# A change to a kernel

A Trainium2 kernel in Tile. Each change is traced through the code before it is run; then its result is given, and at the end why.

## The inputs

From the reference program:

~~~python
kernel_name = 'mk_decoder_postln_d2_seqx_r4_07ccd0'
~~~

The reference program's inputs, by name, type and shape:

~~~text
x: float32 [16, 128, 256]
ctx_1024: float32 [16, 128, 256]
mask_Bx1x1xS2_if1: int32 [16, 1, 1, 128]
L0_attn_c_attn_w: float32 [768, 256]
L0_attn_c_attn_b: float32 [768]
L0_attn_q2l_w: float32 [32, 16]
L0_attn_q2l_b: float32 [32]
L0_attn_kv2l_w: float32 [32, 16]
L0_attn_kv2l_b: float32 [32]
L0_attn_l2o_w: float32 [16, 32]
L0_attn_l2o_b: float32 [16]
L0_attn_wqk_w: float32 [32, 32]
L0_attn_wqk_b: float32 [32]
L0_attn_cproj_w: float32 [256, 256]
L0_attn_cproj_b: float32 [256]
L0_xattn_Wq: float32 [256, 256]
L0_xattn_bq: float32 [256]
L0_xattn_Wk: float32 [256, 256]
L0_xattn_bk: float32 [256]
L0_xattn_Wv: float32 [256, 256]
L0_xattn_bv: float32 [256]
L0_xattn_ln_gamma: float32 [256]
L0_xattn_ln_beta: float32 [256]
L0_ffn_w_gate: float32 [704, 256]
L0_ffn_w_up: float32 [704, 256]
L0_ffn_w_down: float32 [256, 704]
L1_attn_w_attn: float32 [512, 256]
L1_attn_b_attn: float32 [512]
L1_attn_w_k2: float32 [256, 256]
L1_attn_b_k2: float32 [256]
L1_attn_w_proj: float32 [256, 256]
L1_attn_b_proj: float32 [256]
L1_xattn_Wq: float32 [256, 256]
L1_xattn_bq: float32 [256]
L1_xattn_Wk: float32 [256, 256]
L1_xattn_bk: float32 [256]
L1_xattn_Wv: float32 [256, 256]
L1_xattn_bv: float32 [256]
L1_xattn_Wo: float32 [256, 256]
L1_xattn_bo: float32 [256]
L1_xattn_W1: float32 [256, 1024]
L1_xattn_b1: float32 [1024]
L1_xattn_W2: float32 [1024, 256]
L1_xattn_b2: float32 [256]
L1_xattn_g1: float32 [256]
L1_xattn_be1: float32 [256]
L1_xattn_g2: float32 [256]
L1_xattn_be2: float32 [256]
L1_ffn_weight: float32 [256, 256]
L1_ffn_bias: float32 [256]
~~~

## The kernel

This version passes the check below. Parts that the changes do not touch are left out, as marked.

~~~python
from contextlib import ExitStack
import concourse.bass as bass
import concourse.tile as tile
from concourse import mybir
from concourse._compat import with_exitstack
F32 = mybir.dt.float32
BF16 = mybir.dt.bfloat16
I32 = mybir.dt.int32
U32 = mybir.dt.uint32
AF = mybir.ActivationFunctionType
ALU = mybir.AluOpType
AX = mybir.AxisListType
B, T, D, H, HD, LAT = 16, 128, 256, 16, 16, 32
P = 128
NS = 6
W3 = 3 * 4
VW = HD + 1
FF = 704
NFC = 6
HID = 1024
EPS = 1e-5
COLS = [
    ("qkv", 6), ("x0q", 2), ("a1q", 4), ("a1k", 4), ("a1k2", 4), ("x1q", 4), ("x1k", 4), ("b1", 8),
# ... lines 24 to 30 left out
BIASES = [
    ("qkv", 0, 0, 512), ("x0q", 0, 128, 256), ("a1qk", 0, 256, 512), ("a1k2", 0, 384, 256), ("x1q", 2, 384, 256),
# ... lines 33 to 38 left out
    at, out = 0, {}
# ... lines 40 to 45 left out
ARRAYS = [
    ("xT", (P, 2, B * T)), ("x", (B, T, D)), ("ctxT", (P, 2, B * T)), ("mask", (1, B * T)),
# ... lines 48 to 51 left out
    ("w_x0q", (P, 2, D)), ("w_x0kv", (P, 2, 2 * D)),
# ... lines 53 to 58 left out
class Clock:
    def __init__(self):
        self.free = dict(PE=0.0, V=0.0, S=0.0, GP=0.0, Q=1.0)
# ... lines 62 to 67 stand in the diff
        return max((self.wrote.get(self.key(i), ("", 0.0))[1] + 0.06 for i in ins), default=0.0) - begin
    @staticmethod
    def key(ap):
        t = getattr(ap, "tensor", None)
        return getattr(t, "name", None) if t is not None else getattr(ap, "name", None)
    def run(self, eng, out, ins, cost, after=0.0):
        at = self.free[eng]
        k = self.key(out)
        for by, when in (self.wrote.get(k, (eng, 0.0)), self.read.get(k, (eng, 0.0))):
            at = max(at, when + 0.06 if by != eng else 0.0)
        for i in ins:
            by, when = self.wrote.get(self.key(i), (eng, 0.0))
            at = max(at, when + 0.06 if by != eng or eng == "GP" else 0.0)
        end = at + cost
        self.free[eng] = end
        for i in ins:
            self.read[self.key(i)] = max((eng, end), self.read.get(self.key(i), (eng, 0.0)), key=lambda t: t[1])
        self.wrote[k] = (eng, end + after)
        self.last = max(self.last, end + after)
# ... lines 87 to 92 stand in the diff
    n = 1
    for s in ap.shape[1:]:
        n *= s
    return n
class Timed:
    def __init__(self, clock, name, engine):
        self._c, self._n, self._e = clock, name, engine
        self.engine = engine.engine
        self.filler = None
    def fill(self, out, ins):
        bank = self._c.fresh.pop(Clock.key(out), None)
        if bank is None or self.filler is None:
# ... lines 105 to 107 left out
        for _ in range(int(0.7 * self._c.wait(out, ins) / cost)):
            self._c.run("PE", bank, (), cost, 0.17)
            self._e.matmul(bank, lhsT=lhsT, rhs=rhs, start=True, stop=True)
    def _cost(self, op, out, ins, silu=False):
# ... lines 112 to 126 left out
        if self._n == "S":
            cost = 0.175 + n * 0.00081 + 0.09 * columns
            if op == "activation":
                table = "silu" if silu else "exp"
# ... lines 131 to 134 left out
        if self._n == "V":
            if op == "reciprocal":
                return 0.16 + n * 0.0062, 0.0
            if any("ps" in str(Clock.key(i)) for i in ins) or op in ("tensor_reduce", "bn_stats"):
# ... lines 139 to 147 left out
    def __getattr__(self, op):
        f = getattr(self._e, op)
        def call(*args, **kw):
# ... lines 151 to 154 left out
            self._c.run(self._n, aps[0], aps[1:], cost, after)
# ... lines 156 to 158 left out
def decoder_kernel(ctx: ExitStack, tc: tile.TileContext, a: dict, out: bass.AP):
    nc = tc.nc
    clock = Clock()
    V, S, PE, GP = (
        Timed(clock, n, e) for n, e in (("V", nc.vector), ("S", nc.scalar), ("PE", nc.tensor), ("GP", nc.gpsimd))
    )
    const = ctx.enter_context(tc.tile_pool(name="const", bufs=1))
    own = ctx.enter_context(tc.tile_pool(name="own", bufs=1))
    wk = ctx.enter_context(tc.tile_pool(name="wk", bufs=2))
    sm = ctx.enter_context(tc.tile_pool(name="sm", bufs=4))
    ps_s = ctx.enter_context(tc.tile_pool(name="ps_s", bufs=1, space=bass.MemoryType.PSUM))
    ps_p = ctx.enter_context(tc.tile_pool(name="ps_p", bufs=4, space=bass.MemoryType.PSUM))
    turns = {}
    def turn(name, n):
# ... lines 173 to 183 stand in the diff
        return t
    def mine(s, tag, shape, name, dtype=F32):
        return ring(own, f"{tag}{s}", 1, shape, dtype, name)
    w = {}
    def load(name, queue, shape=None, src=None):
        w[name] = const.tile(list(shape or a[name].shape), F32, tag=name, name=name)
        queue.dma_start(out=w[name], in_=a[name] if src is None else src)
        clock.load(w[name], 4 * _cols(w[name]))
    def load_heads(name, at=0, n=H, queue=nc.sync):
        if name not in w:
            w[name] = const.tile([P, 2, a[name].shape[2] // 2], F32, tag=name, name=name)
        src = a[name][:, :, 32 * at : 32 * (at + n)].rearrange("p k (h d) -> p k h d", d=32)
        for kc in range(2):
            queue.dma_start(
                out=w[name][:, kc, HD * at : HD * (at + n)].rearrange("p (h d) -> p h d", d=HD),
                in_=src[:, kc, :, :HD],
            )
            clock.load(w[name], 4 * HD * n, True)
    incoming = {}
    def load_input(b):
        s = b % NS
        t = mine(s, f"x{turn(f'x{s}', 2)}_", [P, 2, P], f"xT_in_{b}")
        nc.sync.dma_start(out=t, in_=a["xT"][:, :, b * T : (b + 1) * T])
        if b < 3:
            clock.load(t, 8 * P)
        else:
            arrives(t)
        incoming[b] = t
    def arrives(t):
        clock.wrote[clock.key(t)] = ("Q", max(clock.free["PE"], clock.free["Q"]) + 2.5)
    def raw(pool, tag, shape, src, queue, **kw):
        t = pool.tile(list(shape), F32, tag=tag, name=f"raw_{tag}", **kw)
        queue.dma_start(out=t, in_=src)
        clock.load(t, 4 * _cols(t))
        return t
    ctx.enter_context(tc.manual_schedule(engines={PE.engine, V.engine, S.engine, GP.engine, nc.sync.engine}))
# ... lines 220 to 226 left out
    raw_v = raw(wk, "e", (P, 2, D), a["w_qkv"][:, :, 2 * D :], nc.scalar, bufs=4)
    brow = own.tile([P, NB - 896], F32, tag="A3", name="brow")
    GP.memset(brow, 0.0)
# ... lines 230 to 234 left out
    clock.load(brow, 4 * 512 * 12 // P, True)
    raw_l2o = raw(own, "C3", (P, 4 * VW), a["w_l2o"], nc.sync)
    load_input(1)
    raws = {"w_gate": [], "w_up": []}
    for name, at, tag, n in (
        ("w_gate", 0, "e", 2), ("w_gate", 2, "A", 2), ("w_gate", 4, "B", 2),
        ("w_up", 0, "C", 2), ("w_up", 2, "D", 2), ("w_up", 4, "t2", 2),
    ):
        src = a[name][:, at : at + n, :]
        if tag in ("e", "t2"):
            t = raw(wk, tag, (P, n, D), src, nc.sync, bufs=4 if tag == "e" else 3)
        else:
            t = raw(own, f"{tag}{NS - 1}", (P, n, D), src, nc.sync)
# ... lines 248 to 251 left out
    for name in ("w_x0kv", "w_x0q", "blk"):
# ... lines 253 to 258 left out
        at = ROW[name]
        return rows[:, at.start - NADD : at.stop - NADD]
    ident = const.tile([P, P], F32, tag="ident", name="ident")
    GP.memset(ident, 0.0)
    GP.affine_select(
        out=ident, in_=ident, compare_op=ALU.not_equal, fill=1.0, base=0, pattern=[[-1, P]], channel_multiplier=1
    )
    unit = const.tile([P, 32], F32, tag="unit", name="unit")
    V.tensor_reduce(unit, ident.rearrange("p (r i) -> p i r", i=32), AX.X, ALU.add)
# ... lines 268 to 278 left out
    for i, name in enumerate(starts):
        if i % 2 == 0:
            pair = own.tile([P, 2, P], F32, tag=("v", "y", "yT", "x0_", "x1_")[i // 2] + str(NS - 1), name="wide")
        wides[name] = pair[:, i % 2, :]
    def widen(name):
        at = starts[name]
        columns = cols[:, at : at + 8 : 2] if isinstance(name, tuple) else cols[:, at : at + 4]
        GP.tensor_copy(
# ... lines 287 to 290 left out
    GP.memset(ones3, 1.0)
    ident_b = const.tile([P, P], BF16, tag="ident_b", name="ident_b")
    GP.tensor_copy(ident_b, ident)
    wqk_b = const.tile([P, 1], F32, tag="wqk_b", name="wqk_b")
    GP.tensor_scalar(wqk_b, col("wqk"), LAT**-0.5, None, ALU.mult)
    causal = const.tile([P, 5, 64], BF16, tag="causal", name="causal")
    for i in range(0, 5, 2):
        n = min(2, 5 - i)
        cm = wk.tile([P, 2, 64], F32, tag="bd", name="cm", bufs=1)
        GP.memset(cm, 0.0)
        GP.affine_select(
# ... lines 302 to 304 left out
        GP.tensor_copy(causal[:, i : i + n, :], cm[:, :n, :])
    causal = causal.rearrange("p a b -> p (a b)")
    maxima = [const.tile([P, 4, 32], BF16, tag=f"maxima{i}", name=f"maxima{i}") for i in range(2)]
    for t in maxima:
        GP.memset(t, 0.0)
    spare = list(maxima)
    half = const.tile([P, 1], F32, tag="half", name="half")
    GP.memset(half, -0.5)
    pick = const.tile([P, 4], BF16, tag="pick", name="pick")
    pick_f = const.tile([P, 4], F32, tag="pick_f", name="pick_f")
    V.tensor_reduce(pick_f, unit[:, :W3].rearrange("p (i c) -> p c i", c=4), AX.X, ALU.add)
# ... lines 316 to 318 left out
    for i, term in ((1, -1753088.0), (2, -2560.0)):
        V.scalar_tensor_tensor(terms, unit[:, i : i + 1], term, terms, ALU.mult, ALU.add)
    parity, parity_half = (const.tile([P, 2], F32, tag=n, name=n) for n in ("parity", "parity_half"))
    for o in range(2):
        V.tensor_reduce(
            parity[:, o : o + 1], ident.rearrange("p (g o d) -> p o g d", o=2, d=HD)[:, o], AX.XY, ALU.add
        )
    dense = [const.tile([P, P], F32, tag=f"dense{o}", name=f"dense{o}") for o in range(2)]
    for o, t in enumerate(dense):
        GP.memset(t, 0.0)
        GP.tensor_copy(
            t[:, 64 * o : 64 * o + 64].rearrange("p (r d) -> p r d", d=HD),
            ident.rearrange("p (r d) -> p r d", d=32)[:, :, :HD],
# ... lines 332 to 335 left out
    GP.memset(strict, 1.0)
    GP.affine_select(
        out=strict, in_=strict, compare_op=ALU.is_gt, fill=0.0, base=0, pattern=[[1, P]], channel_multiplier=-1
    )
    GP.tensor_scalar(parity_half, parity, 0.5, None, ALU.mult)
    rows = const.tile([P, NROW - NADD], F32, tag="rows", name="rows")
    nc.gpsimd.dma_start(out=rows, in_=a["rows"][:, NADD:].partition_broadcast(P))
    clock.load(rows, 4 * (NROW - NADD))
    l2o = own.tile([P, H * VW], F32, tag="B3", name="l2o")
    nc.gpsimd.dma_start(out=l2o, in_=a["rows"][:, ROW["l2o"]].partition_broadcast(P))
    clock.load(l2o, 4 * H * VW)
    def psum(pool, tag, shape, name, dtype=F32):
        t = ring(pool, tag, 4, [P, 512], F32, "ps_" + name)
        clock.fresh[Clock.key(t)] = t[:, :]
# ... lines 350 to 358 left out
            v = v.rearrange("p (a b c) -> p a b c", b=shape[1], c=shape[2])
        return v
    def bank(shape, name, dtype=F32):
# ... lines 362 to 369 stand in the diff
            t = work("silu", 1, [P, n], "term", BF16)
            S.copy(t, left)
            to = dst if i == 1 else work("fC", 1, [P, n], "left")
            V.scalar_tensor_tensor(to, t, later[:, i : i + 1], left, ALU.mult, ALU.add)
            left = to
    bts = [
        (at, const.tile([P, n], BF16, tag=f"bt{at}", name=f"bt{at}"))
        for at, n in ((0, P), (P, 3 * P), (4 * P, 3 * P), (7 * P, NB - 7 * P))
    ]
    def bt(at, n):
        first, t = [i for i in bts if i[0] <= at][-1]
        return t[:, at - first : at - first + n]
    def bias_block(p, name, spread):
# ... lines 383 to 385 left out
        else:
            PE.matmul(p, lhsT=wides[name], rhs=ident, start=True, stop=True)
    def bias_blocks(*blocks):
        at, n = blocks[0][0], len(blocks)
        p = bank((n, P), f"bias_{at}")
        for i, (_, name, spread) in enumerate(blocks):
            bias_block(p[:, i, :], name, spread)
        t = work("t2", 3, [P, n * P], f"bias_{at}")
        S.copy(t, p)
        three_terms(bt(at, n * P), t, n * P)
    bias_blocks((0, "qkv", False))
    PE.filler = (ident_b, ones3.unsqueeze(1).to_broadcast([P, 4, P]))
    place = {name: (g, c, n) for name, g, c, n in BIASES}
    three_terms(bt(896, NB - 896), brow, NB - 896)
    g, c, n = place["a1p"]
    twice = bt(c, n)[32 * g : 32 * g + 32, :]
    GP.tensor_scalar(twice, twice, 2.0, None, ALU.mult)
    bl = const.tile([P, H * VW], BF16, tag="bl", name="bl")
    def bias_row(p, name, waits=()):
        PE.fill(p, waits)
        if name == "l2o":
            g, src = 0, bl
        else:
            g, c, n = place[name]
# ... lines 410 to 446 stand in the diff
        PE.matmul(p, lhsT=bt(c, P), rhs=sel[:, g : g + n // P, :], start=True, stop=False)
        for c in range(p.shape[1]):
            for kc in range(2):
                PE.matmul(
                    p[:, c, :], lhsT=weight[:, kc, c * P : (c + 1) * P], rhs=rhs[:, kc, :], start=False,
                    stop=(kc == 1 and c == p.shape[1] - 1),
                )
# ... lines 454 to 458 left out
    def by_groups(ss, lhsT, rhs, start, stop):
        for c in range(4):
            for r in range(4):
                PE.matmul(ss[:, r, c, :], lhsT=lhsT(r, c), rhs=rhs(r, c), start=start, stop=stop and c == 3)
    def quad(name):
        t = ring(ps_s, "s", 1, [P, 4, 512], F32, "ps_" + name)
        clock.fresh[Clock.key(t)] = t[:, 0, :]
        return t.rearrange("p r (c n) -> p r c n", n=P)
    def by_parity(dst, p):
        for o in range(2):
            S.activation(dst[:, 2 * o : 2 * o + 2, :], p, AF.Identity, scale=parity[:, o : o + 1])
    def attention(b, s, q, k, v, masked, name):
# ... lines 471 to 473 left out
        def begin(ss, transposed_):
            for g in range(4 if masked is None else 0):
                for r in range(4):
                    at = 96 + 32 * (r - g)
                    PE.matmul(
                        ss[rs[g], r, :, :], lhsT=ident_b[rs[r], rs[r]],
                        rhs=causal[rs[r], at : at + P].unsqueeze(1).to_broadcast([32, 4, P]), start=True, stop=False,
                    )
            for r in range(4):
                if masked is not None:
                    m = masked[32 * r : 32 * r + 3, :]
                    o = ones3[32 * r : 32 * r + 3, :]
                    PE.matmul(
                        ss[:, r], lhsT=m if transposed_ else o,
                        rhs=(o if transposed_ else m).unsqueeze(1).to_broadcast([3, 4, P]), start=True, stop=False,
                    )
        yield "PE", "quad", "mx", q, k
# ... lines 491 to 510 stand in the diff
        st = quad(f"st_{name}")
        if masked is not None:
            begin(st, True)
        w3 = [slice(32 * r, 32 * r + W3) for r in range(4)]
        PE.fill(st, [mT])
        for c in range(4):
            for r in range(4):
                PE.matmul(st[:, r, c, :], lhsT=k[rs[r], c, :], rhs=q[rs[r], c % nq, :], start=masked is None, stop=False)
            for r in range(4):
                PE.matmul(
# ... lines 521 to 537 stand in the diff
                h = 8 * (c % 2) + 2 * r + c // 2 if pairs else 8 * (r // 2) + 2 * c + r % 2
                PE.matmul(
                    yp[32 * c : 32 * c + 32, r if pairs else 2 * (r % 2) + r // 2, :], lhsT=v[:, h * VW : h * VW + 32], rhs=e[r][:, c, :],
# ... lines 541 to 552 stand in the diff
        y = mine(s, "y", [P, D], f"y_{name}")
        V.tensor_tensor(
            y.rearrange("p (b i d) -> p b i d" if pairs else "p (i b d) -> p b i d", b=2, d=HD), t[:, :, :, :HD],
            ri.to_broadcast([P, 2, 8, HD]), ALU.mult,
        )
        return y
    def with_bias(b, s, name, tag):
        t = mine(s, tag, [P, D], f"xb_{name}_{b}")
# ... lines 561 to 574 stand in the diff
    def to_grid(dst, src, n, size, top, least, magic, low, name):
# ... lines 576 to 606 stand in the diff
    def fp4(dst, src, width, name):
        yield from to_grid(dst, src, width // 16, 16, 6.0, 1e-12, 1.5 * 2.0**22, 1.0 - 2.0**-23, name)
    def fp6(dst, src, width, name):
        yield from to_grid(dst, src, width // 32, 32, 7.5, 1e-30, 1.5 * 2.0**20, None, name)
    wv = const.tile([P, 2, H * VW], F32, tag="wv", name="wv")
    def fold_values():
        yield "PE", "p"
        t = bank((4, P), "fold_t")
# ... lines 615 to 626 stand in the diff
        PE.matmul(p, lhsT=kT, rhs=raw_l2o, start=True, stop=True)
        m = own.tile([P, 8 * VW], F32, tag="A4", name="fold_md")
# ... lines 629 to 635 stand in the diff
                PE.matmul(
                    p[:, oc * 8 * VW : (oc + 1) * 8 * VW], lhsT=vT[:, 2 * kc + oc, :], rhs=m, start=True, stop=True
                )
            S.copy(wv[:, kc, :], p)
        p = bank((H * VW,), "fold_b")
        for oc in range(2):
            PE.matmul(
                p[:, oc * 8 * VW : (oc + 1) * 8 * VW], lhsT=col("qkv", 4 + oc).to_broadcast([P, P]), rhs=m,
                start=True, stop=False,
            )
            for i in range(2):
                at = (2 * oc + i) * 4 * VW
                PE.matmul(
                    p[:, at : at + 4 * VW], lhsT=col("kv2l").to_broadcast([P, P]), rhs=raw_l2o, start=False, stop=(i == 1)
                )
        V.tensor_tensor(l2o, p, l2o, ALU.add)
        three_terms(bl, l2o, H * VW)
        release("wv", [bl, wv])
    def later_biases():
        for blocks in (
# ... lines 656 to 662 stand in the diff
        v = mine(s, "v", [P, H * VW + HD], f"v_{name}")
        GP.memset(v[:, H * VW :], 0.0)
        return v
    def l0_attn(b, s):
        if b not in incoming:
            load_input(b)
        xT = incoming[b]
        xs[b] = new_x(b, s, "in")
        nc.sync.dma_start(out=xs[b], in_=a["x"][b])
        yield "PE", "p", xT
# ... lines 673 to 678 stand in the diff
        q = mine(s, "B", [P, 4, P], f"q0_{b}")
        k = mine(s, "C", [P, 4, P], f"k0_{b}")
        rot = mine(s, "D", [P, 4, P], f"rot_{b}")
        yield "PE", "quad", qk
        ps = quad(f"lat_{b}")
        PE.fill(ps, [qk])
        parts = [(x + y, x, y, 2 * j) for j, x in enumerate(("q2l", "kv2l")) for y in ("", "_p")]
        for i, (name, _, _, at) in enumerate(parts):
            for c in range(2):
                for r in range(4):
                    PE.matmul(
                        ps[64 * c : 64 * c + 64, r, i, :],
                        lhsT=w["w_" + name][32 * r : 32 * r + 32, 64 * (r % 2) : 64 * (r % 2) + 64],
# ... lines 692 to 708 stand in the diff
        yield "PE", "bt", y
        yT = yield from features(y, s, f"a0_{b}")
        h = yield from out_proj(yT, w["w_cproj"], "cproj", xs[b], s, f"a0_{b}")
        xs[b] = new_x(b, s, "a0")
        yield from layernorm(xs[b], h, f"a0_{b}")
    def context(b, s, name):
        t = mine(s, "ctx", [P, 2, P], f"ctx_{name}_{b}")
        nc.sync.dma_start(out=t, in_=a["ctxT"][:, :, b * T : (b + 1) * T])
        arrives(t)
        return t
    def l0_xattn(b, s, ctx_):
        yield "PE", "p", ctx_
# ... lines 721 to 745 stand in the diff
        z = mine(s, "C", [P, D], f"z_x0_{b}")
        yield from layernorm_affine(z, h, "x0g", xb, f"x0i_{b}")
        xs[b] = new_x(b, s, "x0")
        yield from layernorm(xs[b], z, f"x0_{b}")
    gu = const.tile([P, 2, 2, FF], F32, tag="gu", name="gu")
    down = const.tile([P, NFC, D], F32, tag="down", name="qw_down")
    wf = const.tile([P, 2, D], F32, tag="qw_f1", name="qw_f1")
    def quantised_weights():
        yield ("V",)
        downs = []
        for which, name in enumerate(("w_gate", "w_up")):
            for t, i, j in raws[name]:
                q = t[:, i : i + 2, :].rearrange("p j d -> p (j d)")
                yield from fp4(q, q, 2 * D, f"{name}_{j}")
                yield "PE", "p"
                p = bank((4, P), f"wt_{name}_{j}")
                for jj in range(2):
# ... lines 763 to 774 stand in the diff
                downs.append((which, at // P, n, q))
        for j, f0, n, q in downs:
            yield from fp4(q, q, n, f"down_{j}_{f0}")
            yield "PE", "p"
            t = bank((3, P), f"wt_down_{j}_{f0}")
# ... lines 780 to 800 stand in the diff
        yield from fp4(q, xs[b], D, f"x_{b}")
        qT = yield from features(q, s, f"xq_{b}")
        h = mine(s, "A", [P, FF], f"hh_{b}")
        w2 = FF // 2
        for j in range(2):
            cs = slice(j * w2, (j + 1) * w2)
            yield "PE", "p2", qT
            pg, pu = (bank((w2,), f"{n}_{b}_{j}") for n in ("pg", "pu"))
# ... lines 809 to 825 stand in the diff
        p = bank((D,), f"dn_{b}")
# ... lines 827 to 832 stand in the diff
        yield from layernorm(xs[b], r, f"f0_{b}")
    def l1_attn(b, s):
        xT = yield from features(xs[b], s, f"x1a_{b}")
        sc = HD**-0.5
        q = mine(s, "B", [P, 2, P], f"a1q_{b}")
        k = mine(s, "C", [P, 4, P], f"a1k_{b}")
        qa = mine(s, "A", [P, 2, P], f"a1qa_{b}")
        ka = mine(s, "D", [P, 4, P], f"a1ka_{b}")
# ... lines 841 to 853 stand in the diff
                ALU.mult, ALU.add,
            )
        v = values(s, f"a1_{b}")
        v3 = v[:, : H * VW].rearrange("p (h d) -> p h d", d=VW)
        GP.memset(v3[:, :, HD : HD + 1], 1.0)
        GP.tensor_copy(v3[:, :, :HD], xs[b].rearrange("p (h d) -> p h d", d=HD))
# ... lines 860 to 883 stand in the diff
        )
        m = [pair[r // 2][:, r % 2] for r in range(4)]
        yield "PE", "p", er, *pair
        p = bank((2, P), f"yt_{b}")
        PE.fill(p, m)
        for i in range(2):
            PE.matmul(p[:, i, :], lhsT=y[:, i * P : (i + 1) * P], rhs=ident, start=(i == 0), stop=False)
        for i in range(2):
            for o in range(2):
                for j in range(4):
                    PE.matmul(
                        p[32 * j : 32 * j + 32, i, :],
                        lhsT=er[: P - 1, 4 * i + j, 2 * o : 2 * o + 2, :].rearrange("p o d -> p (o d)"),
# ... lines 897 to 930 stand in the diff
        h = yield from out_proj(yT, w["w_x1o"], "x1o", xs[b], s, f"x1_{b}")
        t = mine(s, "C", [P, D], f"x1_{b}")
        yield from layernorm_affine(t, h, "g1", row("be1"), f"x1i_{b}")
        tT = yield from features(t, s, f"x1t_{b}")
# ... lines 935 to 943 stand in the diff
        p = bank((D,), f"ff2_{b}")
# ... lines 945 to 950 stand in the diff
        yield from layernorm_affine(z, h, "g2", xb, f"x1j_{b}")
        xs[b] = new_x(b, s, "x1")
        yield from layernorm(xs[b], z, f"x1_{b}")
    def l1_ffn(b, s):
        yield "V", xs[b]
        if b + NS < B:
            load_input(b + NS)
        q = mine(s, "y", [P, D], f"f1q_{b}")
        yield from fp6(q, xs[b], D, f"f1_{b}")
        qT = yield from features(q, s, f"f1_{b}")
        h = yield from out_proj(qT, wf, "f1", xs[b], s, f"f1_{b}")
        y = mine(s, "y", [P, D], f"out_{b}")
        yield from layernorm(y, h, f"f1_{b}")
        nc.sync.dma_start(out=out[b], in_=y)
    def stages(b, s):
        ctx_ = context(b, s, "")
        yield from l0_attn(b, s)
        yield from l0_xattn(b, s, ctx_)
        yield from l0_ffn(b, s)
        yield from l1_attn(b, s)
# ... lines 971 to 977 stand in the diff
        if name == "place":
            name = f"place{NS - 1}"
# ... lines 980 to 987 stand in the diff
            at = max([at] + (tiles or [self.ready]))
# ... lines 989 to 1011 stand in the diff
    for name in ("w_x1q", "w_x1k"):
# ... lines 1013 to 1026 stand in the diff
def _arrays(i):
    import numpy as np
    f = np.float32
# ... lines 1030 to 1058 left out
    x1q = heads32(X1["bq"]).reshape(4, P).T.copy()
    x1q[HD::32] = HD**0.5
    cols = {
# ... lines 1062 to 1065 left out
        "x0q": X0["bq"].reshape(2, P).T,
# ... lines 1067 to 1083 left out
    out = {
        "xT": split(i["x"].reshape(-1, D).T), "x": i["x"], "ctxT": split(i["ctx_1024"].reshape(-1, D).T),
        "mask": i["mask_Bx1x1xS2_if1"].reshape(1, -1),
        "cols": np.concatenate([cols[n] for n, _ in COLS], 1),
        "rows": np.concatenate([rows[n] for n, _ in ROWS])[None, :],
# ... lines 1089 to 1093 left out
        "w_x0q": split(X0["Wq"].T), "w_x0kv": split(np.concatenate([X0["Wk"], X0["Wv"]], 0).T),
# ... lines 1095 to 1122 left out
~~~

## The check

Each version is built for the chip and then run in the instruction-level simulator with its race detector on. The run must end, and the outputs must be finite and agree with the reference within bounds. A version can fail by a data race, a semaphore race, a deadlock, NaN or inf, wrong values, a read of memory that it has not written, or a refusal by the build. The simulator fills memory that was never written with NaN and refuses most reads of bytes that still belong to an earlier tile. Tile gives a tile its slot at its first write; tiles of one tag take their slots in the order in which the code first writes them, while other ready work may be reordered; a deadlock over slots is found when the kernel is built.

## Change 1, to the kernel above

~~~diff
--- before.py
+++ after.py
@@ -62,6 +62,7 @@
         self.wrote, self.read = {}, {}
         self.mode = self.table = None
         self.last = 0.0
+        self.kept = set()
         self.fresh = {}
     def wait(self, out, ins):
         begin = max(self.free["PE"], self.read.get(self.key(out), ("", 0.0))[1] + 0.06)
@@ -87,6 +88,8 @@
     def load(self, out, size, small=False):
         self.free["Q"] += size * P / (0.28e6 if not small else 0.1e6)
         self.wrote[self.key(out)] = ("Q", self.free["Q"] + 2.0)
+    def ends(self, ap):
+        return float("inf") if self.key(ap) in self.kept else self.done(ap)
     def done(self, ap):
         return max(t.get(self.key(ap), ("", 0.0))[1] for t in (self.wrote, self.read))
 def _cols(ap):
@@ -173,11 +176,16 @@
         turns[name] = turns.get(name, -1) + 1
         return turns[name] % n
     rings = {}
+    size = {}
+    opened = []
     def ring(pool, tag, bufs, shape, dtype, name):
         t = pool.tile(shape, dtype, tag=tag, name=name, bufs=bufs)
         held = rings.setdefault(tag, [])
+        size[tag] = bufs
+        opened.append(t)
+        clock.kept.add(clock.key(t))
         if len(held) >= bufs:
-            old = min(held, key=clock.done)
+            old = min(held, key=clock.ends)
             held.remove(old)
             clock.read[Clock.key(t)] = ("", clock.done(old))
         held.append(t)
@@ -362,8 +370,9 @@
         return psum(ps_p, "p", shape, name, dtype)
     def work(tag, bufs, shape, name, dtype=F32):
         return ring(wk, tag, bufs, shape, dtype, name)
-    def small(n, tag, name, bufs=4):
-        return ring(sm, tag, bufs, [P, n], F32, name)
+    now = []
+    def small(n, tag, name):
+        return ring(sm, f"{tag}{now[-1].s}", 1, [P, n], F32, name)
     def three_terms(dst, src, n):
         left = src
         for i in range(2):
@@ -410,37 +419,39 @@
             src = bt(c, n)
         PE.matmul(p, lhsT=sel[:, g, :], rhs=src, start=True, stop=False)
     def moments(h, name):
+        yield "V", h
         st = small(6, "bnst", f"st_{name}")
         V.bn_stats(st, h)
         mv = small(2, "bnmv", f"mv_{name}")
         V.bn_aggr(mv, st)
-        ve = small(1, "ve", f"ve_{name}")
-        GP.tensor_scalar(ve, mv[:, 1:2], EPS, None, ALU.add)
-        r = small(1, "rstd", f"rstd_{name}")
-        GP.tensor_tensor(r, ve, half, ALU.pow)
-        return mv[:, 0:1], r
+        yield "GP", mv
+        t = small(3, "rstd", f"rstd_{name}")
+        GP.tensor_scalar(t[:, 0:1], mv[:, 1:2], EPS, None, ALU.add)
+        r = t[:, 1:2]
+        GP.tensor_tensor(r, t[:, 0:1], half, ALU.pow)
+        return mv[:, 0:1], r, t[:, 2:3]
     def layernorm(dst, h, name):
-        m, r = moments(h, name)
-        mr = small(1, "mr_", f"mr_{name}")
+        m, r, mr = yield from moments(h, name)
         GP.tensor_scalar(mr, m, r, -1.0, ALU.mult, ALU.mult)
-        yield "S", mr
+        yield "S", mr, h
         S.activation(dst, h, AF.Identity, bias=mr, scale=r)
     def layernorm_affine(dst, h, g, shift, name):
-        m, r = moments(h, name)
+        m, r, _ = yield from moments(h, name)
+        yield "V", m
         V.scalar_tensor_tensor(h, h, m, row(g), ALU.subtract, ALU.mult)
-        yield "V", r, shift
+        yield "V", r, shift, h
         V.scalar_tensor_tensor(dst, h, r, shift, ALU.mult, ALU.add)
     xs = {}
     def new_x(b, s, name):
         k = turn(f"x{s}", 2)
         return mine(s, f"x{k}_", [P, D], f"x_{name}_{b}")
     def transposed(src, n_chunks, dst, name):
-        for c0 in range(0, n_chunks, 4):
-            n = min(4, n_chunks - c0)
-            t = bank((n, P), f"tr_{name}_{c0}")
-            for i in range(n):
-                PE.transpose(t[:, i, :], src[:, (c0 + i) * P : (c0 + i + 1) * P], ident)
-            S.copy(dst[:, c0 : c0 + n, :], t)
+        yield "PE", "p", src
+        t = bank((n_chunks, P), f"tr_{name}")
+        for i in range(n_chunks):
+            PE.transpose(t[:, i, :], src[:, i * P : (i + 1) * P], ident)
+        yield "S", t
+        S.copy(dst, t)
     def project(p, weight, rhs, bias):
         PE.fill(p, [rhs])
         g, c, n = place[bias]
@@ -491,20 +502,22 @@
         ss = quad(f"s_{name}")
         begin(ss, False)
         by_groups(ss, lambda r, c: q[rs[r], c % nq, :], lambda r, c: k[rs[r], c, :], False, True)
+        yield "V", ss
         nm = small(16, "nm", f"nm_{name}")
         V.tensor_reduce(nm, ss.rearrange("p r c n -> p (r c) n"), AX.X, ALU.max, negate=True)
         nm = nm.rearrange("p (r c) -> p r c", c=4)
         mx = spare.pop(0)
-        left = [small(16, "left", f"left{i}_{name}").rearrange("p (r c) -> p r c", c=4) for i in range(2)]
+        left = small(16, "left", f"left_{name}").rearrange("p (r c) -> p r c", c=4)
         V.tensor_copy(mx[:, :, 0:4], nm)
-        V.tensor_tensor(left[0], nm, mx[:, :, 0:4], ALU.subtract)
-        V.tensor_copy(mx[:, :, 4:8], left[0])
-        V.tensor_tensor(mx[:, :, 8:12], left[0], mx[:, :, 4:8], ALU.subtract)
+        V.tensor_tensor(left, nm, mx[:, :, 0:4], ALU.subtract)
+        V.tensor_copy(mx[:, :, 4:8], left)
+        V.tensor_tensor(mx[:, :, 8:12], left, mx[:, :, 4:8], ALU.subtract)
         yield "PE", "p", mx
         t = bank((P,), f"tm_{name}", BF16)
         PE.transpose(t, mx.rearrange("p r c -> p (r c)"), ident_b)
         release("mx", [mx])
         spare.append(mx)
+        yield "S", "mT", t
         mT = work("mT", 2, [P, P], f"mT_{name}", BF16)
         S.copy(mT, t)
         yield "PE", "quad", "e", mT
@@ -521,17 +534,18 @@
                     st[:, r, c, :], lhsT=pick[w3[r], c : c + 1].to_broadcast([W3, P]), rhs=mT[w3[r], :],
                     start=False, stop=masked is None or c == 3,
                 )
-        pair = []
+        pair = [work("e", 4, [P, 2, 4, P], f"e_{name}_{i}") for i in range(2)]
         for i in range(2):
-            pair.append(work("e", 4, [P, 2, 4, P], f"e_{name}_{i}"))
+            yield "S", st, *pair
             S.activation(pair[i], st[:, 2 * i : 2 * i + 2], AF.Exp)
             if masked is None:
+                yield "GP", pair[i], pair[1], *([st] if i == 0 else [])
                 GP.affine_select(
                     out=pair[i], in_=pair[i], compare_op=ALU.is_ge, fill=0.0, base=0, pattern=[[0, 8], [1, P]],
                     channel_multiplier=-1,
                 )
         e = [pair[r // 2][:, r % 2] for r in range(4)]
-        yield "PE", "p", pair[1], v
+        yield "PE", "p", *pair, v
         yp = bank((4, P), f"yp_{name}")
         for r in range(4):
             for c in range(4):
@@ -541,12 +555,14 @@
                     start=True, stop=True,
                 )
         release("e", pair)
+        yield "S", "t2", yp
         ys = work("t2", 3, [P, 4, P], f"ys_{name}")
         S.copy(ys, yp)
         yield "PE", "p", ys
         t = bank((4 * P,), f"ty_{name}")
         for c in range(4):
             PE.transpose(t[:, c * P : (c + 1) * P], ys[:, c, :], ident)
+        yield "V", t
         t = t.rearrange("p (i b d) -> p b i d" if pairs else "p (b i d) -> p b i d", b=2, d=32)
         ri = small(16, "ri", f"ri_{name}").rearrange("p (b i d) -> p b i d", b=2, d=1)
         V.reciprocal(ri, t[:, :, :, HD : HD + 1])
@@ -561,14 +577,14 @@
         GP.tensor_tensor(t, xs[b], row(name), ALU.add)
         return t
     def features(y, s, name):
-        yield "PE", "p", y
         yT = mine(s, "yT", [P, 2, P], f"yT_{name}")
-        transposed(y, 2, yT, name)
+        yield from transposed(y, 2, yT, name)
         return yT
     def out_proj(yT, weight, bias, residual, s, name):
         yield "PE", "p", yT
         p = bank((D,), f"op_{name}")
         product(p, yT, weight, bias)
+        yield "V", p
         h = mine(s, "yT", [P, D], f"h_{name}")
         V.tensor_tensor(h, p, residual, ALU.add)
         return h
@@ -576,31 +592,31 @@
         width = n * size
         lock = "fC" if width > D else "fc"
         yield "V", lock, src
+        st = work(lock, 1, [P, width], f"fc_{name}")
         s3 = src.rearrange("p (n s) -> p n s", s=size)
-        am, sc, rc = (small(n, k, f"{k}_{name}", 2) for k in ("am", "sc", "rc"))
+        am, sc, rc = (ring(sm, k + lock, 1, [P, n], F32, f"{k}_{name}") for k in ("am", "sc", "rc"))
         V.tensor_reduce(am, s3, AX.X, ALU.max, apply_absolute_value=True)
         V.tensor_scalar(sc, am, 1.0 / top, least, ALU.mult, ALU.max)
         V.reciprocal(rc, sc)
         if low is not None:
             V.tensor_scalar(rc, rc, low, None, ALU.mult)
+        yield "V", rc, sc, st
         xn = dst
         x3 = xn.rearrange("p (n s) -> p n s", s=size)
-        yield "V", rc
         V.tensor_tensor(x3, s3, rc.unsqueeze(2).to_broadcast([P, n, size]), ALU.mult)
-        yield "V", xn
-        st = work(lock, 1, [P, width], f"fc_{name}")
+        yield "V", xn, sc, st
         V.tensor_scalar(st.bitcast(U32), xn.bitcast(U32), 0x7F800000, None, ALU.bitwise_and)
         V.tensor_scalar(st, st, 1.0, magic, ALU.max, ALU.mult)
         if low is None:
+            yield "S", "silu", xn, st, sc
             ab = work("silu", 1, [P, width], f"ft_{name}")
             S.activation(ab, xn, AF.Abs)
+            yield "V", ab, st, sc
             V.scalar_tensor_tensor(xn, ab, -(2.0**-23), xn, ALU.mult, ALU.add)
-        yield "V", xn, st
+        yield "V", xn, st, sc
         V.tensor_tensor(xn, xn, st, ALU.add)
-        yield "V", xn
         V.tensor_tensor(xn, xn, st, ALU.subtract)
-        release(lock, [st])
-        yield "V", xn
+        yield "V", xn, sc, st
         V.tensor_tensor(
             dst.rearrange("p (n s) -> p n s", s=size), x3, sc.unsqueeze(2).to_broadcast([P, n, size]), ALU.mult
         )
@@ -615,12 +631,13 @@
         for kc in range(2):
             for oc in range(2):
                 PE.transpose(t[:, 2 * kc + oc, :], raw_v[:, kc, oc * P : (oc + 1) * P], ident)
+        yield "S", t
         vT = own.tile([P, 4, P], F32, tag="B4", name="fold_vT")
         S.copy(vT, t)
         yield "PE", "p"
         t = bank((P,), "fold_k")
         PE.transpose(t, w["w_kv2l"], ident)
-        kT = work("fc", 1, [P, P], "fold_kT")
+        kT = own.tile([P, P], F32, tag="D4", name="fold_kT")
         S.copy(kT, t)
         yield "PE", "p"
         p = bank((4 * VW,), "fold_m")
@@ -629,7 +646,7 @@
         GP.memset(m, 0.0)
         S.copy(m[:64, : 4 * VW], p[:64, :])
         S.copy(m[64:, 4 * VW :], p[64:, :])
-        yield "PE", "p2"
+        yield "PE", "p2", "fC", "silu"
         for kc in range(2):
             p = bank((H * VW,), f"fold_w{kc}")
             for oc in range(2):
@@ -656,7 +673,7 @@
             ((128, "x0q", False), (256, "a1q", True), (384, "a1k2", True)),
             ((512, "x1k", True), (640, "b1", False), (768, "b1b", False)),
         ):
-            yield "PE", "p"
+            yield "PE", "p", "t2", "fC", "silu"
             bias_blocks(*blocks)
         release("bt", [t for _, t in bts])
     def values(s, name):
@@ -673,6 +690,7 @@
         p = bank((4, P), f"qk_{b}")
         project(p, w["w_qkv"], xT, "qkv")
         qk = mine(s, "A", [P, 4, P], f"qk_{b}")
+        yield "S", p
         S.copy(qk, p)
         cos = w["cosT"].unsqueeze(1).to_broadcast([P, 4, P])
         sin = w["sinT"].unsqueeze(1).to_broadcast([P, 4, P])
@@ -692,17 +710,21 @@
                         rhs=qk[32 * r : 32 * r + 32, at + c, :], start=True, stop=True,
                     )
         for j, dst in ((0, rot), (2, k)):
+            yield "V", "t22", ps
             ro = [work("t2", 3, [P, 4, P], f"rope{i}_{j}_{b}") for i in range(2)]
             for i, tab in enumerate((cos, sin)):
                 V.scalar_tensor_tensor(ro[i], ps[:, :, j + i, :], col(parts[j + i][0]), tab, ALU.add, ALU.mult)
+            yield "GP", *ro, *([ps] if j == 0 else [])
             GP.tensor_tensor(dst, ro[0], ro[1], ALU.add)
         yield "PE", "p", rot
         p = bank((4, P), f"qfk_{b}")
         PE.matmul(p, lhsT=w["w_wqk"], rhs=rot, start=True, stop=True)
+        yield "S", p
         S.activation(q, p, AF.Identity, bias=wqk_b, scale=LAT**-0.5)
         yield "PE", "p", "wv", xT
         p = bank((H * VW,), f"v0_{b}")
         product(p, xT, wv, "l2o")
+        yield "S", p
         v = values(s, f"a0_{b}")
         S.copy(v[:, : H * VW], p)
         y = yield from attention(b, s, q, k, v, None, f"a0_{b}")
@@ -721,25 +743,29 @@
         p = bank((2 * D,), f"x0kv_{b}")
         product(p, ctx_, w["w_x0kv"], "x0kv")
         kv = mine(s, "A", [P, 2 * D], f"kv_{b}")
+        yield "S", p
         S.copy(kv, p)
         xT = yield from features(xs[b], s, f"x0_{b}")
-        yield "PE", "p", kv, xT
+        yield "PE", "p2", kv, xT
         p2 = bank((2, P), f"x0m_{b}")
         for c in range(2):
             PE.matmul(
                 p2[:, c, :], lhsT=kv[:, c * P : (c + 1) * P], rhs=kv[:, D + c * P : D + (c + 1) * P],
                 start=True, stop=True,
             )
+        p = bank((2, P), f"x0q_{b}")
+        project(p, w["w_x0q"], xT, "x0q")
+        yield "S", p, p2
+        qT = mine(s, "B", [P, 2, P], f"x0q_{b}")
+        S.copy(qT, p)
+        yield "V", "bd", p2
         bd = work("bd", 1, [P, 2, P], f"bd_{b}")
         V.tensor_tensor(bd, p2, w["blk"].unsqueeze(1).to_broadcast([P, 2, P]), ALU.mult)
-        p = bank((2, P), f"x0q_{b}")
-        project(p, w["w_x0q"], xT, "x0q")
-        qT = mine(s, "B", [P, 2, P], f"x0q_{b}")
-        S.copy(qT, p)
         yield "PE", "p", bd, qT
         p3 = bank((2, P), f"x0a_{b}")
         for c in range(2):
             PE.matmul(p3[:, c, :], lhsT=qT[:, c, :], rhs=bd[:, c, :], start=True, stop=True)
+        yield "V", p3
         h = mine(s, "yT", [P, D], f"h_x0_{b}")
         V.tensor_tensor(h, p3.rearrange("p a b -> p (a b)"), xs[b], ALU.add)
         xb = with_bias(b, s, "x0b", "y")
@@ -763,12 +789,12 @@
                     for kc in range(2):
                         PE.transpose(p[:, 2 * kc + jj, :], q[:, jj * D + kc * P : jj * D + (kc + 1) * P], ident)
                 n = min(2 * P, FF - j * P)
+                yield "S", p
                 for kc in range(2):
                     S.copy(
                         gu[:, which, kc, j * P : j * P + n],
                         p[:, 2 * kc : 2 * kc + 2, :].rearrange("p j n -> p (j n)")[:, :n],
                     )
-                yield ("V",)
             for at, n in ((0, 384), (384, 320)):
                 q = mine(NS - 1, "ABCD"[len(downs)], [P, n], f"raw_down_{which}_{at}")
                 nc.sync.dma_start(out=q, in_=a["w_down"][:, which, at : at + n])
@@ -780,21 +806,22 @@
             for f in range(3):
                 m = min(P, n - f * P)
                 PE.transpose(t[:m, f, :], q[:, f * P : f * P + m], ident)
+            yield "S", t
             if f0 == 0:
                 S.copy(down[:, 0:3, j * P : (j + 1) * P], t)
             else:
                 S.copy(down[:, 3:5, j * P : (j + 1) * P], t[:, 0:2, :])
                 S.copy(down[:64, 5, j * P : (j + 1) * P], t[:64, 2, :])
-            yield ("V",)
         release("gu", [gu, down])
         release("place", [gu])
         for j in range(2):
+            yield "V", "t2"
             q = work("t2", 3, [P, D], f"raw_f1_{j}")
             nc.sync.dma_start(out=q, in_=a["w_f1"][:, j, :])
-            yield ("V",)
+            arrives(q)
+            yield "V", q
             yield from fp6(q, q, D, f"wf1_{j}")
-            yield "PE", "p"
-            transposed(q, 2, wf[:, :, j * P : (j + 1) * P], f"wf1_{j}")
+            yield from transposed(q, 2, wf[:, :, j * P : (j + 1) * P], f"wf1_{j}")
     def l0_ffn(b, s):
         yield "V", "gu", xs[b]
         q = mine(s, "y", [P, D], f"xq_{b}")
@@ -809,17 +836,20 @@
             for which, p in enumerate((pg, pu)):
                 for kc in range(2):
                     PE.matmul(p, lhsT=qT[:, kc, :], rhs=gu[:, which, kc, cs], start=(kc == 0), stop=(kc == 1))
+            yield "S", "silu", pg, pu
             si = work("silu", 1, [P, w2], f"silu_{b}_{j}")
             S.activation(si, pg, AF.Silu)
+            yield "V", si, pu
             V.tensor_tensor(h[:, cs], si, pu, ALU.mult)
         yield from fp4(h, h, FF, f"h_{b}")
-        yield "PE", "p2", h
         hT = [mine(s, "B", [P, 4, P], f"hT0_{b}"), mine(s, "C", [P, 2, P], f"hT1_{b}")]
-        transposed(h, 4, hT[0], f"hq_{b}")
+        yield from transposed(h, 4, hT[0], f"hq_{b}")
+        yield "PE", "p"
         t = bank((2, P), f"tr_hq_{b}_5")
         for f in (4, 5):
             n = min(P, FF - f * P)
             PE.transpose(t[:n, f - 4, :], h[:, f * P : f * P + n], ident)
+        yield "S", t
         S.copy(hT[1][:, 0, :], t[:, 0, :])
         S.copy(hT[1][:64, 1, :], t[:64, 1, :])
         yield "PE", "p", *hT
@@ -827,6 +857,7 @@
         for f in range(NFC):
             n = min(P, FF - f * P)
             PE.matmul(p, lhsT=hT[f // 4][:n, f % 4, :], rhs=down[:n, f, :], start=(f == 0), stop=(f == NFC - 1))
+        yield "V", p
         r = mine(s, "yT", [P, D], f"h_f0_{b}")
         V.tensor_tensor(r, p, xs[b], ALU.add)
         xs[b] = new_x(b, s, "f0")
@@ -841,13 +872,17 @@
         yield "PE", "p", xT
         p = bank((4, P), f"a1qk_{b}")
         project(p, w["w_a1qk"], xT, "a1qk")
+        yield "S", p
         S.activation(q, p[:, 0:2, :], AF.Identity, scale=sc)
+        by_parity(k, p[:, 2:4, :])
+        yield "V", q
         V.scalar_tensor_tensor(qa, q, 0.02, q, ALU.mult, ALU.min)
-        by_parity(k, p[:, 2:4, :])
         yield "PE", "p", xT
         p = bank((2, P), f"a1k2_{b}")
         project(p, w["w_a1k2"], xT, "a1k2")
+        yield "S", p
         S.activation(ka[:, 2:4, :], p, AF.Tanh, scale=sc * 0.01)
+        yield "GP", ka
         for o in range(2):
             GP.tensor_scalar(
                 ka[:, 2 * o : 2 * o + 2, :], ka[:, 2:4, :], parity_half[:, o : o + 1], parity_half[:, o : o + 1],
@@ -860,24 +895,28 @@
         ahead = mine(s, "yT", [P, D], f"ahead_{b}")
         nc.sync.dma_start(out=ahead[: P - 1, :], in_=xs[b][1:P, :])
         y = yield from attention(b, s, q, k, v, None, f"a1_{b}")
-        yield "PE", "quad", "e", ka, qa
+        yield "V", y
         er = mine(s, "C", [P, 8, 4, HD], f"er_{b}")
         GP.memset(er[:, :, 1:3, :], 0.0)
         V.tensor_tensor(
             er[: P - 1, :, 0:4:3, :], ahead[: P - 1, :].rearrange("p (n o d) -> p n o d", o=2, d=HD),
             y[: P - 1, :].rearrange("p (n o d) -> p n o d", o=2, d=HD), ALU.subtract,
         )
+        yield "PE", "quad", "e", ka, qa
         ss = quad(f"ma_{b}")
         rs = [slice(32 * r, 32 * r + 32) for r in range(4)]
         for c in range(4):
             for r in range(4):
                 PE.matmul(ss[:, r, c, :], lhsT=ka[rs[r], c, :], rhs=qa[rs[r], c % 2, :], start=True, stop=True)
         pair = [work("e", 4, [P, 2, 4, P], f"maT_{b}_{i}") for i in range(2)]
+        yield "V", ss, *pair
         V.tensor_tensor(
             pair[0].rearrange("p r c n -> p (r c) n"), ss[:, 0:2].rearrange("p r c n -> p (r c) n"),
             strict.unsqueeze(1).to_broadcast([P, 8, P]), ALU.mult,
         )
+        yield "S", ss, *pair
         S.copy(pair[1], ss[:, 2:4])
+        yield "GP", *pair
         GP.affine_select(
             out=pair[1], in_=pair[1], compare_op=ALU.is_gt, fill=0.0, base=0, pattern=[[0, 8], [1, P]],
             channel_multiplier=-1,
@@ -897,34 +936,42 @@
                         rhs=m[j][: P - 1, 2 * o + i, :], start=False, stop=(i == 1 and o == 1),
                     )
         release("e", pair)
+        yield "S", p
         yT = mine(s, "yT", [P, 2, P], f"yT_a1_{b}")
         S.copy(yT, p)
         h = yield from out_proj(yT, w["w_a1p"], "a1p", xs[b], s, f"a1_{b}")
         xs[b] = new_x(b, s, "a1")
         yield from layernorm(xs[b], h, f"a1_{b}")
     def l1_xattn(b, s, ctx_):
+        yield "V", "mi"
         mi = work("mi", 2, [P, P], f"mi_{b}", I32)
         nc.sync.dma_start(out=mi, in_=a["mask"][:, b * T : (b + 1) * T].partition_broadcast(P))
         q = mine(s, "B", [P, 2, P], f"x1q_{b}")
         k = mine(s, "C", [P, 4, P], f"x1k_{b}")
-        yield "PE", "p", ctx_
+        arrives(mi)
+        yield "V", "mb", mi
         mb = work("mb", 2, [P, P], f"mb_{b}")
         V.tensor_scalar(mb, mi, 0.0, None, ALU.not_equal)
         mr = mine(s, "mr", [P, P], f"mr_{b}", BF16)
         V.tensor_scalar(mr, mi, 0.0, terms, ALU.is_equal, ALU.mult)
+        yield "PE", "p", ctx_, mb
         p = bank((2, P), f"x1k_{b}")
         project(p, w["w_x1k"], ctx_, "x1k")
+        yield "S", p, mb
         by_parity(k, p)
+        yield "GP", k, mb
         GP.tensor_tensor(k, k, mb.unsqueeze(1).to_broadcast([P, 4, P]), ALU.mult)
         yield "PE", "p", ctx_
         p = bank((H * VW,), f"x1v_{b}")
         product(p, ctx_, w["w_x1v"], "x1v")
+        yield "S", p
         v = values(s, f"x1_{b}")
         S.copy(v[:, : H * VW], p)
         xT = yield from features(xs[b], s, f"x1_{b}")
         yield "PE", "p", xT
         p = bank((2, P), f"x1q_{b}")
         project(p, w["w_x1q"], xT, "x1q")
+        yield "S", p
         S.activation(q, p, AF.Identity, scale=HD**-0.5)
         y = yield from attention(b, s, q, k, v, mr, f"x1_{b}")
         yT = yield from features(y, s, f"x1y_{b}")
@@ -935,9 +982,10 @@
         ff = []
         for i in range(2):
             yield "PE", "p", tT
-            ff.append(mine(s, "AD"[i], [P, 4, P], f"ff{i}_{b}"))
             p = bank((4, P), f"ff_{b}_{i}")
             project(p, w["w_1"][:, :, 4 * i * P : 4 * (i + 1) * P], tT, f"b1_{i}")
+            yield "S", p
+            ff.append(mine(s, "AD"[i], [P, 4, P], f"ff{i}_{b}"))
             S.activation(ff[i], p, AF.Relu)
         xb = with_bias(b, s, "be2", "B")
         yield "PE", "p", *ff
@@ -945,6 +993,7 @@
         bias_row(p, "x1b2", ff)
         for c in range(8):
             PE.matmul(p, lhsT=ff[c // 4][:, c % 4, :], rhs=w["w_2"][:, c, :], start=False, stop=(c == 7))
+        yield "V", p
         h = mine(s, "yT", [P, D], f"h_ff_{b}")
         V.tensor_tensor(h, p, t, ALU.add)
         z = mine(s, "y", [P, D], f"z_x1_{b}")
@@ -971,7 +1020,9 @@
         yield from l1_xattn(b, s, ctx_)
         yield from l1_ffn(b, s)
         release(f"place{s}", [xs[b]])
-    free = {"fc": [0.0], "fC": [0.0], "e": [0.0, 0.0], "mx": [0.0, 0.0], "gu": [], "wv": [], "bt": []}
+    places = {"quad": ("s", 1), "p": ("p", 1), "p2": ("p", 2), "t2": ("t2", 1), "t22": ("t2", 2)}
+    places.update((tag, (tag, 1)) for tag in ("fc", "fC", "silu", "bd", "mT", "mi", "mb"))
+    free = {"e": [0.0, 0.0], "mx": [0.0, 0.0], "gu": [], "wv": [], "bt": []}
     for s in range(NS):
         free[f"place{s}"] = [0.0] if s < NS - 1 else []
     def release(name, tiles):
@@ -980,8 +1031,8 @@
         at = max(clock.done(t) for t in tiles)
         free[name].extend([at] * (B if name in ("gu", "wv", "bt") else 1))
     class Run:
-        def __init__(self, age, gen, need):
-            self.age, self.gen, self.need, self.ready = age, gen, need, 0.0
+        def __init__(self, age, s, gen, need):
+            self.age, self.s, self.gen, self.need, self.ready, self.held = age, s, gen, need, 0.0, []
         def start(self):
             at = clock.free[self.need[0]]
             tiles = [clock.wrote.get(clock.key(n), ("", 0.0))[1] + 0.06 for n in self.need[1:] if not isinstance(n, str)]
@@ -989,23 +1040,31 @@
             for n in self.need[1:]:
                 if not isinstance(n, str):
                     continue
-                if n == "quad" or n[0] == "p" and n in ("p", "p2"):
-                    held = sorted(clock.done(t) for t in rings.get("s" if n == "quad" else "p", []))
-                    k = 1 if n == "quad" else int(n[1:] or 1)
-                    if len(held) == (1 if n == "quad" else 4):
+                if n in places:
+                    tag, k = places[n]
+                    held = sorted(clock.ends(t) for t in rings.get(tag, []))
+                    if len(held) == size.get(tag):
                         at = max(at, held[k - 1])
                 elif not free[n]:
                     return None
                 else:
                     at = max(at, min(free[n]))
+            if at == float("inf"):
+                return None
             return at
         def step(self):
             for n in self.need[1:]:
                 if isinstance(n, str) and n in free:
                     free[n].remove(min(free[n]))
             clock.last = 0.0
+            now[:] = [self]
             self.need = next(self.gen, None)
             self.ready = clock.last
+            named = [clock.key(n) for n in (self.need or ())[1:] if not isinstance(n, str)]
+            was = self.held + opened
+            self.held = [t for t in was if clock.key(t) in named]
+            clock.kept.difference_update({clock.key(t) for t in was} - set(named))
+            opened.clear()
     for name, at in (("w_a1qk", 0), ("w_a1qk", H), ("w_a1k2", 0)):
         load_heads(name, at)
     load("w_a1p", nc.sync)
@@ -1013,14 +1072,19 @@
         load_heads(name)
     for name in ("w_x1v", "w_x1o", "w_1", "w_2"):
         load(name, nc.sync)
-    runs = [Run(-1, fold_values(), ("PE",)), Run(0.7, later_biases(), ("PE",)), Run(0.5, quantised_weights(), ("V",))]
+    runs = [
+        Run(-1, NS, fold_values(), ("PE",)), Run(0.7, NS, later_biases(), ("PE",)),
+        Run(0.5, NS, quantised_weights(), ("V",)),
+    ]
+    opened.clear()
+    clock.kept.clear()
     for b in range(B):
-        runs.append(Run(b, stages(b, b % NS), ("PE", f"place{b % NS}")))
+        runs.append(Run(b, b % NS, stages(b, b % NS), ("PE", f"place{b % NS}")))
     while runs:
         able = [(r.start(), r.age, r) for r in runs]
         able = [r for r in able if r[0] is not None]
         first = min(r[0] for r in able)
-        run = min((r for r in able if r[0] <= first + 0.35), key=lambda r: r[1])[2]
+        run = min((r for r in able if r[0] <= first), key=lambda r: (not r[2].held, round(r[2].ready / 3), r[1]))[2]
         run.step()
         if run.need is None:
             runs.remove(run)
~~~

### Trace

1. Hunks in order.
- `Clock`: a `kept` set, and `ends` returning infinity for kept tiles.
- `ring`: records `size`, `opened`, `kept`; evicts by `clock.ends` in the model.
- `small`: tag per place `s`, one buffer, pool `sm`.
- `moments`, `layernorm`, `layernorm_affine`, `transposed`, `features`, `out_proj`: become or use split generators; `ve`, `rstd`, `mr` merge into `t[:, 0:3]`.
- `attention`: more yields; both `pair` tiles made early; one `left`.
- `to_grid`: `st` made early; `am/sc/rc` per lock, one buffer.
- Fold: `kT` moves to own tag `D4`. Stages: yields before evacuations; `x0q` moves ahead of `bd` in the `x0m` step, which now asks for `p2`; `er` moves ahead of the yield for the `ma` quad.
- Scheduler: `places` replaces the counters for `fc` and `fC` and the old test of `rings` for PSUM; `held` feeds the priority; the 0.35 window goes.

2. Is every split generator driven? `m, r, mr = yield from moments(...)` and `m, r, _ = yield from moments(...)` match the three returned values. `transposed` is called in `features`, the `wf1` step and for `hT[0]`, each with `yield from`. The three-argument `small(n, tag, name)` suits every printed call. `now` is filled by `now[:] = [self]` before `next`, so `now[-1].s` exists; the background runs with s = 6 reach no printed `small` call.

3. Space in `sm`. Before, with 32-byte padding: 352 bytes of small tags times 4 = 1408, plus am/sc/rc of 192 bytes (44 floats) times 3 times 2 = 1152, giving 2560. After: bnst, bnmv, rstd at 32 and nm, left, ri at 64, so 288 times 6 = 1728, plus 3 times (64 + 192) = 768, giving 2496. No growth.

4. Values of the merged statistics tile. GpSimd writes `t[:, 0:1]`, then `r` in column 1, then `mr` in column 2; ScalarE reads columns 2 and 1. No column is read before its write. The GpSimd-to-GpSimd reads stay on one core's partitions, and Tile orders them. `left` is written, copied to bf16 and subtracted in turn by VectorE, with the same arithmetic as `left[0]`.

5. Can a one-buffer per-place tile be overwritten while live? In `layernorm`, `r` and `mr` are last read by the activation before the same generator calls `moments` again. The stages of two batches of one place cannot overlap, because `place{s}` comes back only at `release(f"place{s}", [xs[b]])`; only the next batch's input is opened ahead, by `load_input(b + NS)` in `l1_ffn`. For `er` in tag `C`, the last readers of `k` are score matmuls inside `attention`, written earlier. `ahead` in `yT` is read by the `er` subtract before the later `yT` tile.

6. `kept` rule: `self.held = [t for t in was if clock.key(t) in named]`, so a tile unnamed at one yield is dropped for good. PSUM tiles first: `ss` is named until the reduce; `tm` by `"S", "mT", t`; `st` through both exps; `yp`, `ty`; `ps` for both rope trips (j = 0 names it through the GP yield, j = 2 lets it go after its V reads); `p2` across `yield "S", p, p2` and `"V", "bd", p2`; `pu` through `"V", si, pu`. All stay covered to their last reader's issue.

7. SBUF shared tags. `mT` is named until the st matmuls, `mb` through three yields to the GpSimd multiply, `bd` to its matmul. In `to_grid`, `st` and `sc` are named at every yield to the last multiply, so the one-buffer `sc` is protected by its lock. At i = 1, `yield "GP", pair[i], pair[1]` omits `pair[0]`. Does that matter? Tag `e` is limited by the counter `free["e"]`, not by `places`, and it returns only at `release("e", pair)`. Two pairs fill four slots.

8. A gap: `q = work("t2", 3, ...)` for `raw_f1` goes into `fp6(q, q, ...)`, and `yield "V", rc, sc, st` does not name it. It is dropped though live until its transposes. The planner then counts three `t2` slots where two are free. The raw `w_up` piece in `t2` is likewise outside `rings`, since `raw` calls `pool.tile`. Can this close a cycle? Two `ro` tiles fit the two remaining slots. A `ys` beside them makes ScalarE wait for the GpSimd add written later; that add needs only VectorE results already issued. A cycle needs a GpSimd instruction between them that depends on a ScalarE one behind the wait. The add is ready about a microsecond after `ro`, so the earliest-start choice normally puts it first. If `ys` is live and `ro[1]` waits, the release is four PE transposes that need only `ys` and a bank. Possible, not shown.

9. Can every run return None? The main hold-and-wait edges: p waits for mT, t2, bd or silu; mT for quad and e; e for p; t2 (`ys`) for p; bd for p; quad (`ps`) for t22. Holders of `silu` (`si`, `ab`) wait for no place. For p, mT and e: four p holders, two mT holders and two e holders make eight runs, against six stages. For t2: four p holders and three `ys` make seven. For bd: four holders of `p2` plus one holder of `bd` make five runs, so this is countable, but all five must stand at the same line of `l0_xattn` together. Staggered arrivals make that remote.

10. Fold. `p2` but three banks (`fold_w0`, `fold_w1`, `fold_b`): if two others are kept, the third takes `fold_w0`'s bank, whose reader `S.copy(wv[:, kc, :], p)` is already written. `kT` in `D4` could meet `rot_4`; batch 4's input is timed by `arrives` after the whole modelled weight queue, and fold has age -1 with its sources loaded early. `rot_4`'s one matmul reads no ScalarE result from after the copy either, but it needs a bank. `raw_v` occupies an `e` slot only until the fold's first step.

11. Operand legality: the new instructions are moves of existing ones. No GpSimd op gained a PSUM operand; the `st` and `ps` in GP yields are only scheduling names. The two-bank `x0q` step uses separate tiles, so no accumulation groups share a bank. Added DMA-side lines (`arrives`) touch only the clock; Tile supplies the semaphores.

12. Weighing: values, space and data dependences close. The remaining risk is a slot cycle at build, from the untracked `t2` tiles of step 8, or else an empty `able` list from step 9, on which `min` fails; neither is forced by the printed lines. The riskiest new access is `ro[1]` in `t2`, covered by `"t22"` only as far as the planner's count of `t2` slots holds (step 8). The forecast is a pass, with deadlock as the main alternative.

Verdict before the run: it passes the check (chance of passing: 66 in 100).

### Result

The version passed the check.

## Why change 1 passed

A near version deadlocked:

~~~text
DeadlockException: Deadlock detected!
Tile left_421 (needed by I-422, InstTensorScalarPtr from kernel.py::159) is waiting for a slot of tag 'fC' of pool 'wk' (bufs=1); all of that tag's slots are held by fc_w_gate_0_338.
Tile ps_lat_1_461 (needed by I-462, InstMatmult from kernel.py::159) is waiting for a slot of tag 's' of pool 'ps_s' (bufs=1); all of that tag's slots are held by ps_lat_0_366.
Tile raw_down_0_0_785 (needed by I-786, InstDMACopy from kernel.py::800) is waiting for a slot of tag 'A5' of pool 'own' (bufs=1); all of that tag's slots are held by raw_A5_111.
If the tiles on a line above must be live at the same time, raise bufs= for their tag or give some of them another tag.
[cut]
~~~

From that version to this one:

~~~diff
--- before.py
+++ after.py
@@ -617,5 +617,5 @@
         V.tensor_tensor(xn, xn, st, ALU.add)
         V.tensor_tensor(xn, xn, st, ALU.subtract)
-        yield "V", xn, sc
+        yield "V", xn, sc, st
         V.tensor_tensor(
             dst.rearrange("p (n s) -> p n s", s=size), x3, sc.unsqueeze(2).to_broadcast([P, n, size]), ALU.mult
@@ -647,5 +647,5 @@
         S.copy(m[:64, : 4 * VW], p[:64, :])
         S.copy(m[64:, 4 * VW :], p[64:, :])
-        yield "PE", "p2"
+        yield "PE", "p2", "fC", "silu"
         for kc in range(2):
             p = bank((H * VW,), f"fold_w{kc}")
@@ -674,5 +674,5 @@
             ((512, "x1k", True), (640, "b1", False), (768, "b1b", False)),
         ):
-            yield "PE", "p"
+            yield "PE", "p", "t2", "fC", "silu"
             bias_blocks(*blocks)
         release("bt", [t for _, t in bts])
~~~

The easiest break is tag `fC`, one slot in `wk`. `to_grid` takes it for `st` and holds it over several yields. `three_terms` also takes it, for `left` (`work("fC", 1, [P, n], "left")`), and is called from `fold_values` and `later_biases`. The code's rule is that a run is chosen only if every place its yield names can be had. A place whose tiles are kept counts as infinite, so `start` returns None.

In the near version those two runs yielded only `"PE", "p2"` and `"PE", "p"`. The planner could therefore issue `left` while a `w_gate` piece was midway in `to_grid`. The message shows it: `left_421` waits for `fC`, held by `fc_w_gate_0_338`. Both writers run on VectorE under `manual_schedule`, so likely the remaining VectorE readers of `st` stood behind the write of `left`. The other two lines are likely consequences.

The passing version has `yield "PE", "p2", "fC", "silu"` and `yield "PE", "p", "t2", "fC", "silu"`. `st` is named until its last reader is issued, as it already was in the near version, so `left` now comes afterwards. The other differing line, `yield "V", xn, sc, st`, comes after the last read of `st`. It keeps `fC` until `sc`, a one-buffer tile of that lock, has been read, and the message does not show that this fault occurred. The message does not say which of the two runs wrote `left_421`. In the first kernel neither yield named `fC`. No printed lock guarded that pair there; the issue order likely kept it apart (not run).

On a chip. No chip run of this version is shown, and a pass in the simulator leaves that open.

The trace in hindsight. The forecast was right, but the deciding hazard was not reached. Steps 7 and 10 follow `st`, `sc`, banks and `kT`, yet no step asks who else opens `fC`; `left` in `three_terms` is never tested against it, nor the `"fC", "silu"` added to the two yields. Step 9 is false in "all five must stand at the same line": the holder of `bd` waits one yield after the others, at `yield "PE", "p", bd, qT`. Its "four holders of `p2`" is false too: `yield "PE", "p2", kv, xT` asks for two banks, so with three of the four kept `held[k - 1]` is infinite and a fourth run cannot enter. The sums of step 3 (2560 and 2496) hold. Step 8's ordering of `ro` and `ys` rests on estimated timing. The pass settles the doubts of steps 8 and 9 for this issue order only.

To carry over. When a hand-ordered Tile kernel replaces lock counters by named places, list every function that opens a single-slot tag shared between runs, helpers such as `three_terms` included, and check that each yield before such a call names that tag, or that another lock or the issue order keeps the runs apart.
